# Opening stage: the destination one-hots of the first node tile move to the Vector engine, and the Scalar engine's start-up work is reordered

A Trainium2 kernel in raw Bass, reviewed for correctness before it was run.

## The reference

~~~python
import numpy as np
import jax
import jax.numpy as jnp
def _softmax(x, axis=-1):
    return jax.nn.softmax(x, axis=axis)
def _gelu(x):
    return jax.nn.gelu(x, approximate=True)
def _silu(x):
    return jax.nn.silu(x)
def _sigmoid(x):
    return jax.nn.sigmoid(x)
def _layernorm(x, axis=-1, eps=1e-05):
    m = jnp.mean(x, axis=axis, keepdims=True)
    v = jnp.var(x, axis=axis, keepdims=True)
    return (x - m) / jnp.sqrt(v + eps)
def _scatter_add(tgt, idx, src, axis=0):
    return tgt.at[idx].add(src)
def _segment_sum(src, seg, n):
    return jax.ops.segment_sum(src, seg, n)
kernel_name = 'mk_gnn_ffn_d2_gnn_r16_b27157'
def setup_inputs(seed: int=0):
    np.random.seed(seed)
    _w = jnp.asarray
    def _rec_inputs():
        import jax
        import jax.numpy as jnp
        _gk = jax.random.key(seed)
        x = -0.0003019 + 1 * jax.random.normal(jax.random.fold_in(_gk, 1), (1250, 1024), jnp.float32)
        src = jax.random.randint(jax.random.fold_in(_gk, 2), (20000,), 0, 1250, jnp.int32)
        dst = jax.random.randint(jax.random.fold_in(_gk, 3), (20000,), 0, 1250, jnp.int32)
        _o = jnp.argsort(dst, stable=True)
        src = src[_o]
        dst = dst[_o]
        return (x, src, dst)
    x, src, dst = _rec_inputs()
    def _L0_gnn_setup():
        import jax, jax.numpy as jnp
        import numpy as np
        N, IN_FEAT, OUT_FEAT, HEADS, E = (1250, 1024, 256, 4, 20000)
        NEG_SLOPE = 0.2
        key = jax.random.key(seed)
        k1, k2, k3, k4, k5, k6 = jax.random.split(key, 6)
        h = jax.random.normal(k1, (N, IN_FEAT), dtype=jnp.float32)
        src = jax.random.randint(k2, (E,), 0, N, dtype=jnp.int32)
        dst = jax.random.randint(k3, (E,), 0, N, dtype=jnp.int32)
        W = jax.random.normal(k4, (HEADS, IN_FEAT, OUT_FEAT), dtype=jnp.float32) * (1.0 / np.sqrt(IN_FEAT))
        a_l = jax.random.normal(k5, (HEADS, OUT_FEAT), dtype=jnp.float32) * (1.0 / np.sqrt(OUT_FEAT))
        a_r = jax.random.normal(k6, (HEADS, OUT_FEAT), dtype=jnp.float32) * (1.0 / np.sqrt(OUT_FEAT))
        return {'h': h, 'W': W, 'a_l': a_l, 'a_r': a_r, 'src': src, 'dst': dst}
    _L0_gnn_all = _L0_gnn_setup()
    _L0_gnn_in = {k: v for k, v in _L0_gnn_all.items() if k in ('W', 'a_l', 'a_r')}
    del _L0_gnn_all
    def _L0_ffn_setup():
        import jax, jax.numpy as jnp
        import numpy as np
        N_HEADS = 4
        RAILS = 64
        RAIL_W = 16
        MULT = 4
        N_EMBD = RAILS * RAIL_W
        B, T = (4, 128)
        key = jax.random.key(seed)
        k1, k2, k3, k4 = jax.random.split(key, 4)
        x = jax.random.normal(k1, (B, T, N_EMBD), dtype=jnp.float32)
        rail_maker = jax.random.normal(k2, (N_HEADS, RAILS, RAIL_W, RAIL_W), dtype=jnp.float32) * 0.02
        rail_up_proj = jax.random.normal(k3, (N_HEADS, RAILS, RAIL_W * MULT, RAIL_W), dtype=jnp.float32) * 0.02
        w_cproj = jax.random.normal(k4, (N_EMBD, N_EMBD * MULT * N_HEADS), dtype=jnp.float32) * 0.02
        return {'x': x, 'rail_maker': rail_maker, 'rail_up_proj': rail_up_proj, 'w_cproj': w_cproj}
    _L0_ffn_all = _L0_ffn_setup()
    _L0_ffn_in = {k: v for k, v in _L0_ffn_all.items() if k in ('rail_maker', 'rail_up_proj', 'w_cproj')}
    del _L0_ffn_all
    def _L1_gnn_setup():
        import jax, jax.numpy as jnp
        import numpy as np
        N = 1250
        E = 20000
        D_IN = 1024
        D_OUT = 1024
        key = jax.random.key(seed)
        k1, k2, k3, k4 = jax.random.split(key, 4)
        x = jax.random.normal(k1, (N, D_IN), dtype=jnp.float32)
        edge_index = jax.random.randint(k2, (2, E), 0, N, dtype=jnp.int64)
        W = jax.random.normal(k3, (D_OUT, D_IN), dtype=jnp.float32) * (1.0 / np.sqrt(D_IN))
        b = jax.random.normal(k4, (D_OUT,), dtype=jnp.float32) * 0.01
        return {'x': x, 'edge_index': edge_index, 'W': W, 'b': b}
    _L1_gnn_all = _L1_gnn_setup()
    _L1_gnn_in = {k: v for k, v in _L1_gnn_all.items() if k in ('W', 'b')}
    del _L1_gnn_all
    def _L1_ffn_setup():
        import jax, jax.numpy as jnp
        import numpy as np
        HIDDEN = 1024
        INTER = 256
        N_EXPERTS = 8
        def geglu(x, w1, w2, w3):
            return jax.nn.gelu(x @ w1, approximate=False) * (x @ w2) @ w3
        key = jax.random.key(seed)
        ks = jax.random.split(key, 8)
        s = 0.02
        x = jax.random.normal(ks[0], (2, 128, HIDDEN), dtype=jnp.float32)
        w1s = jax.random.normal(ks[1], (HIDDEN, INTER), dtype=jnp.float32) * s
        w2s = jax.random.normal(ks[2], (HIDDEN, INTER), dtype=jnp.float32) * s
        w3s = jax.random.normal(ks[3], (INTER, HIDDEN), dtype=jnp.float32) * s
        W1 = jax.random.normal(ks[4], (N_EXPERTS, HIDDEN, INTER), dtype=jnp.float32) * s
        W2 = jax.random.normal(ks[5], (N_EXPERTS, HIDDEN, INTER), dtype=jnp.float32) * s
        W3 = jax.random.normal(ks[6], (N_EXPERTS, INTER, HIDDEN), dtype=jnp.float32) * s
        Wg = jax.random.normal(ks[7], (HIDDEN, N_EXPERTS), dtype=jnp.float32) * s
        return {'x': x, 'w1s': w1s, 'w2s': w2s, 'w3s': w3s, 'W1': W1, 'W2': W2, 'W3': W3, 'Wg': Wg}
    _L1_ffn_all = _L1_ffn_setup()
    _L1_ffn_in = {k: v for k, v in _L1_ffn_all.items() if k in ('w1s', 'w2s', 'w3s', 'W1', 'W2', 'W3', 'Wg')}
    del _L1_ffn_all
    return {'x': x, 'src': src, 'dst': dst, 'L0_gnn_W': _L0_gnn_in['W'], 'L0_gnn_a_l': _L0_gnn_in['a_l'], 'L0_gnn_a_r': _L0_gnn_in['a_r'], 'L0_ffn_rail_maker': _L0_ffn_in['rail_maker'], 'L0_ffn_rail_up_proj': _L0_ffn_in['rail_up_proj'], 'L0_ffn_w_cproj': _L0_ffn_in['w_cproj'], 'L1_gnn_W': _L1_gnn_in['W'], 'L1_gnn_b': _L1_gnn_in['b'], 'L1_ffn_w1s': _L1_ffn_in['w1s'], 'L1_ffn_w2s': _L1_ffn_in['w2s'], 'L1_ffn_w3s': _L1_ffn_in['w3s'], 'L1_ffn_W1': _L1_ffn_in['W1'], 'L1_ffn_W2': _L1_ffn_in['W2'], 'L1_ffn_W3': _L1_ffn_in['W3'], 'L1_ffn_Wg': _L1_ffn_in['Wg']}
def reference(x, src, dst, L0_gnn_W, L0_gnn_a_l, L0_gnn_a_r, L0_ffn_rail_maker, L0_ffn_rail_up_proj, L0_ffn_w_cproj, L1_gnn_W, L1_gnn_b, L1_ffn_w1s, L1_ffn_w2s, L1_ffn_w3s, L1_ffn_W1, L1_ffn_W2, L1_ffn_W3, L1_ffn_Wg):
    import jax
    import jax.numpy as jnp
    def _L0_gnn_ref(h, W, a_l, a_r, src, dst):
        import jax, jax.numpy as jnp
        import numpy as np
        N, IN_FEAT, OUT_FEAT, HEADS, E = (1250, 1024, 256, 4, 20000)
        NEG_SLOPE = 0.2
        z = jnp.einsum('ni,hif->nhf', h, W)
        el = jnp.einsum('nhf,hf->nh', z, a_l)
        er = jnp.einsum('nhf,hf->nh', z, a_r)
        e = jax.nn.leaky_relu(el[src] + er[dst], NEG_SLOPE)
        m = jax.ops.segment_max(e, dst, num_segments=N)
        ex = jnp.exp(e - m[dst])
        s = jax.ops.segment_sum(ex, dst, num_segments=N)
        alpha = ex / s[dst]
        out = jax.ops.segment_sum(alpha[:, :, None] * z[src], dst, num_segments=N)
        return out.reshape(N, HEADS * OUT_FEAT)
    def _L0_ffn_ref(x, rail_maker, rail_up_proj, w_cproj):
        import jax, jax.numpy as jnp
        import numpy as np
        N_HEADS = 4
        RAILS = 64
        RAIL_W = 16
        MULT = 4
        N_EMBD = RAILS * RAIL_W
        B, T = (4, 128)
        b, t, _ = x.shape
        xr = x.reshape(b, t, RAILS, RAIL_W)
        y = jnp.einsum('btri,hrij->bthrj', xr, rail_maker)
        z = jnp.einsum('bthrj,hrkj->bthrk', y, rail_up_proj)
        h = jax.nn.gelu(z.reshape(b, t, -1), approximate=False)
        out = h @ w_cproj.T
        return out
    def _L1_gnn_ref(x, edge_index, W, b):
        import jax, jax.numpy as jnp
        import numpy as np
        N = 1250
        E = 20000
        D_IN = 1024
        D_OUT = 1024
        num_nodes = x.shape[0]
        self_idx = jnp.arange(num_nodes, dtype=edge_index.dtype)
        ei = jnp.concatenate([edge_index, jnp.stack([self_idx, self_idx], axis=0)], axis=1)
        row, col = (ei[0], ei[1])
        h = jnp.einsum('nd,od->no', x, W) + b
        deg = jnp.zeros((num_nodes,), dtype=h.dtype).at[row].add(1.0)
        deg_inv_sqrt = deg ** (-0.5)
        norm = deg_inv_sqrt[row] * deg_inv_sqrt[col]
        msg = norm[:, None] * h[col]
        out = jax.ops.segment_sum(msg, row, num_segments=num_nodes)
        return out
    def _L1_ffn_ref(x, w1s, w2s, w3s, W1, W2, W3, Wg):
        import jax, jax.numpy as jnp
        import numpy as np
        HIDDEN = 1024
        INTER = 256
        N_EXPERTS = 8
        def geglu(x, w1, w2, w3):
            return jax.nn.gelu(x @ w1, approximate=False) * (x @ w2) @ w3
        B, T, C = x.shape
        xf = x.reshape(-1, C)
        shared = geglu(xf, w1s, w2s, w3s)
        logits = xf @ Wg
        idx = jnp.argmax(logits, axis=-1)
        final = jnp.zeros_like(xf)
        for e in range(N_EXPERTS):
            y = geglu(xf, W1[e], W2[e], W3[e])
            final = final + jnp.where((idx == e)[:, None], y, 0.0)
        return (shared + final).reshape(B, T, C)
    edge_index = jnp.stack([src, dst])
    x = x + _L0_gnn_ref(_layernorm(x, axis=-1), L0_gnn_W, L0_gnn_a_l, L0_gnn_a_r, src, dst)
    x = x + _L0_ffn_ref(_layernorm(x, axis=-1)[None], L0_ffn_rail_maker, L0_ffn_rail_up_proj, L0_ffn_w_cproj)[0]
    x = x + _L1_gnn_ref(_layernorm(x, axis=-1), edge_index, L1_gnn_W, L1_gnn_b)
    x = x + _L1_ffn_ref(_layernorm(x, axis=-1)[None], L1_ffn_w1s, L1_ffn_w2s, L1_ffn_w3s, L1_ffn_W1, L1_ffn_W2, L1_ffn_W3, L1_ffn_Wg)[0]
    return x
_drawn_inputs = setup_inputs
def setup_inputs(seed=0):
    import zlib
    import numpy as np
    out = dict(_drawn_inputs(seed))
    spreads = {}
    factors = {'L0_ffn_rail_maker': 5.476,
     'L0_ffn_rail_up_proj': 5.202,
     'L0_ffn_w_cproj': 5.906,
     'L1_gnn_b': 4.796}
    for name, (base, spread) in spreads.items():
        noise = np.random.default_rng([zlib.crc32(name.encode()), seed]).standard_normal(out[name].shape)
        drawn = base * np.exp(spread * noise) if base else spread * noise
        out[name] = jnp.asarray(drawn.astype(out[name].dtype))
    for name, factor in factors.items():
        out[name] = (out[name] * factor).astype(out[name].dtype)
    return out
~~~

## The kernel before

This version passed the check below.

Parts that the change does not touch are left out, as marked.

~~~python
from contextlib import ExitStack
import concourse.bass as bass
from concourse import mybir
F32 = mybir.dt.float32
F32R = mybir.dt.float32r
F16 = mybir.dt.float16
I32 = mybir.dt.int32
U16 = mybir.dt.uint16
ALU = mybir.AluOpType
ACT = mybir.ActivationFunctionType
AX = mybir.AxisListType
NODES = 1250
DIM = 1024
EDGES = 20000
HEADS = 4
P = 125
TILES = NODES // P
CHUNKS = EDGES // P
GROUP = 4
GROUPS = CHUNKS // GROUP
HEAD_F = DIM // HEADS
KT = DIM // 128
BANK = 512
RAILS = 64
RAIL_W = 16
RAIL_UP = 64
PAIRS = RAILS // 2
EXPERTS = 8
INTER = 256
SLOT = 128
SLOTS = (NODES - EXPERTS) // SLOT + EXPERTS
SLOPE = 0.2
EPS = 1e-5
FAR = -1e30
TINY = 2.0 ** -90
EXPONENT = 0x7F800000
INVERT = 0x7F000000
XN_UP = 256.0
W_UP = 13
COMB_UP = 13
HID_UP = 5
H_UP = 14
WIDE = 112
LARGE = 2048
PICKS = 16
GATE_DOWN = 28
OUT_DOWN = 2.0 ** (GATE_DOWN - 2 * W_UP) / XN_UP
class Core:
# ... lines 49 to 51 left out
    def sb(self, name, shape, dt):
        return self.ctx.enter_context(self.nc.sbuf_tensor(f"{self.stage}_{name}", shape, dt))
    def ps(self, name, shape):
        return self.ctx.enter_context(self.nc.psum_tensor(f"{self.stage}_{name}", shape, F32))
    def sem(self, name):
        semaphore = self.nc.alloc_semaphore(f"{self.stage}_{name}")
# ... lines 58 to 67 left out
SPLIT = (("hi", "hi"), ("hi", "lo"), ("lo", "hi"))
def rows_to(queue, to, source, done):
    queue.dma_start(to[0:WIDE], source[0:WIDE]).then_inc(done, 16)
    queue.dma_start(to[WIDE:P], source[WIDE:P]).then_inc(done, 16)
def opening(nc, ident, room, counts, ct, cnt, deg, indeg, X_all, x, w, a_l, a_r, z_d, el, er, src, dst, maker, up, combs, scales, spare, eps):
    OCTETS = RAILS // 8
    LATE = 6
    X = X_all[0:P]
    with ExitStack() as ctx:
        c = Core(nc, ctx, "open")
        src_f, dst_f = c.sb("src_f", [P, 2 * CHUNKS], F32), c.sb("dst_f", [P, 2 * CHUNKS], F32)
        src_i, dst_i = c.sb("src_i", [P, CHUNKS], I32), c.sb("dst_i", [P, CHUNKS], I32)
        ends, ends_col = c.sb("ends", [P, 2 * GROUPS], F32), c.sb("ends_col", [2 * GROUPS, 1], F32)
        least_of = c.sb("least_of", [P, GROUPS], F32)
        iota_i = c.sb("iota_i", [P, NODES], I32)
        zeros_h = c.sb("zeros_h", [P, P], F16)
        iota_h = c.sb("iota_h", [P, NODES], F16)
        hot_src = [c.sb(f"hot_src{k}", [P, NODES], F16) for k in range(GROUP)]
        hot_dst = [c.sb(f"hot_dst{k}", [P, P], F16) for k in range(GROUP)]
        apart = [c.sb(f"apart{k}", [P, P], F16) for k in range(GROUP)]
        up_i, down_i = c.sb("up_i", [TILES, GROUPS], I32), c.sb("down_i", [TILES, GROUPS], I32)
        begin_i, before_i = c.sb("begin_i", [TILES, 1], I32), c.sb("before_i", [TILES, TILES], I32)
# ... lines 90 to 94 left out
        last, width = c.sb("last", [TILES, 1], F32), c.sb("width", [TILES, 1], F32)
        bounds = c.sb("bounds", [TILES, 3], I32)
        warm = c.sb("warm", [1, 1], F32)
        wz = c.sb("wz", [128, KT, DIM], F32)
# ... lines 99 to 127 left out
        ps_z = c.ps("ps_z", [P, 2, BANK])
        iotas, own_set, side_set, ident_zero, ident_set = [c.sem(n) for n in ("iotas", "own_set", "side_set", "ident_zero", "ident_set")]
        edges_in, weights_in, rows_in = c.sem("edges_in"), c.sem("weights_in"), c.sem("rows_in")
        x_in, wz_in = [c.sem(f"x_in{t}") for t in range(TILES)], [c.sem(f"wz_in{k}") for k in range(KT)]
        floats, ends_mine, ends_turned, ends_set, ends_out = [c.sem(n) for n in ("floats", "ends_mine", "ends_turned", "ends_set", "ends_out")]
        width_set, offset_out, warm_set = c.sem("width_set"), c.sem("offset_out"), c.sem("warm_set")
        step, bounds_out = c.sem("bound_step"), c.sem("bounds_out")
        spread_set, comb_sum, comb_set, peaks_set, tops_set = [c.sem(n) for n in ("spread_set", "comb_sum", "comb_set", "peaks_set", "tops_set")]
        scale_step, hi_set, lo_set = c.sem("scale_step"), c.sem("hi_set"), c.sem("lo_set")
        src_ready, dst_ready, apart_set, hot_used = c.sem("src_ready"), c.sem("dst_ready"), c.sem("apart_set"), c.sem("hot_used")
        counted, f_ready, u_ready = c.sem("counted"), c.sem("f_ready"), c.sem("u_ready")
        turned, tu_ready, u_stored = c.sem("turned"), c.sem("tu_ready"), c.sem("u_stored")
# ... lines 140 to 146 left out
        Z_UP = 14
        columns = [(0, BANK), (BANK, 2 * BANK), (2 * BANK, NODES)]
        def load_bounds(eng, t):
            first = eng.value_load(bounds[t:t + 1, 0:1], min_val=0, max_val=GROUPS - 1)
            groups = eng.value_load(bounds[t:t + 1, 1:2], min_val=1, max_val=GROUPS)
            done = eng.value_load(bounds[t:t + 1, 2:3], min_val=0, max_val=CHUNKS * TILES)
            return first, groups, done
        with nc.Block() as block:
            @block.sync
# ... lines 156 to 182 left out
            def _(pool):
                nc.gpsimd.memset(ident[:], 0.0).then_inc(ident_zero, 1)
                pool.wait_ge(ident_zero, 1)
                nc.gpsimd.affine_select(out=ident[:], in_=ident[:], compare_op=ALU.not_equal, fill=1.0, base=0,
                                        pattern=[[-1, 128]], channel_multiplier=1).then_inc(ident_set, 1)
                nc.gpsimd.iota(up_i[:], [[1, GROUPS]], base=1, channel_multiplier=0).then_inc(iotas, 1)
                nc.gpsimd.iota(down_i[:], [[-1, GROUPS]], base=GROUPS - 1, channel_multiplier=0).then_inc(iotas, 1)
                nc.gpsimd.iota(begin_i[:], [[0, 1]], base=0, channel_multiplier=P).then_inc(iotas, 1)
                nc.gpsimd.iota(before_i[:], [[1, TILES]], base=0, channel_multiplier=-1).then_inc(iotas, 1)
                nc.gpsimd.iota(iota_i[:], [[1, NODES]], base=0, channel_multiplier=0).then_inc(iotas, 1)
                nc.gpsimd.memset(zeros_h[:], 0.0).then_inc(iotas, 1)
                nc.gpsimd.memset(own_low[:], 1.0).then_inc(own_set, 1)
                pool.wait_ge(own_set, 1)
# ... lines 196 to 202 left out
                pool.wait_ge(w_summed, KT)
                nc.gpsimd.partition_all_reduce(w_tops[:, 0:KT], w_sums[:], 128, bass.bass_isa.ReduceOp.max).then_inc(w_tops_set, 1)
                for t in range(TILES):
                    if t == 0:
# ... lines 207 to 209 left out
                    if t == 0:
                        pool.wait_ge(peaks_set, OCTETS)
                        nc.gpsimd.partition_all_reduce(tops[:, 0:OCTETS], peaks[:], 128, bass.bass_isa.ReduceOp.max).then_inc(tops_set, 1)
            @block.vector
            def _(dve):
                nc.vector.memset(warm[:], 1.0).then_inc(warm_set, 1)
                nc.vector.memset(eps[:], EPS)
                nc.vector.memset(eps_down[:], EPS / XN_UP ** 2).then_inc(eps_set, 1)
                dve.wait_ge(iotas, 6)
                nc.vector.tensor_copy(up_to[:], up_i[:])
                nc.vector.tensor_copy(down_to[:], down_i[:])
                nc.vector.tensor_copy(begin[:], begin_i[:])
                nc.vector.tensor_scalar(before[:], before_i[:], 0.0, None, ALU.is_gt).then_inc(step, 1)
                dve.wait_ge(edges_in, 32)
                nc.vector.tensor_copy(dst_f[:, 0:CHUNKS], dst_i[:]).then_inc(floats, 1)
                nc.vector.tensor_copy(src_f[:, 0:CHUNKS], src_i[:])
                dve.wait_ge(floats, 1)
                by_group = dst_f[:, 0:CHUNKS].rearrange("p (g c) -> p g c", c=GROUP)
                nc.vector.tensor_reduce(least_of[:], by_group, AX.X, ALU.min).then_inc(floats, 1)
                nc.vector.tensor_reduce(ends[:, 0:GROUPS], by_group, AX.X, ALU.max)
                dve.wait_ge(floats, 2)
                nc.vector.tensor_scalar(ends[:, GROUPS:2 * GROUPS], least_of[:], -1.0, None, ALU.mult).then_inc(ends_mine, 1)
                nc.vector.tensor_copy(iota_h[:], iota_i[:]).then_inc(iotas, 1)
                dve.wait_ge(ends_turned, 1)
                nc.vector.tensor_reduce(ends_col[:], ps_z[0:2 * GROUPS, 0, 0:P], AX.X, ALU.max).then_inc(ends_set, 1)
# ... lines 235 to 246 left out
                dve.wait_ge(step, 5)
                nc.vector.tensor_scalar(low[:], low1[:], -1.0, float(GROUPS - 1), ALU.mult, ALU.add).then_inc(step, 1)
                dve.wait_ge(step, 6)
                nc.vector.scalar_tensor_tensor(last[:], low[:], 1.0, high[:], ALU.add, ALU.max).then_inc(step, 1)
                dve.wait_ge(step, 7)
                nc.vector.tensor_tensor(width[:], last[:], low[:], ALU.subtract).then_inc(width_set, 1)
                nc.vector.tensor_copy(bounds[:, 0:1], low[:])
                dve.wait_ge(width_set, 1)
                nc.vector.tensor_copy(bounds[:, 1:2], width[:])
                dve.wait_ge(offset_out, 1)
                nc.vector.tensor_scalar(bounds[:, 2:3], ps_z[0:TILES, 1, 128:129], float(GROUP), None, ALU.mult).then_inc(bounds_out, 1)
                dve.wait_ge(own_set, 3)
                nc.vector.tensor_reduce(side[:], own[:, :, 0].rearrange("p (a b) -> p b a", b=2), AX.X,
                                        ALU.add).then_inc(side_set, 1)
                def stats(n, lo, hi):
                    for t in range(lo, hi):
                        dve.wait_ge(x_in[t], 32)
                        st = row_stats(nc, stat, X, t)
                    st.then_inc(stat_set, 1)
                    dve.wait_ge(stat_set, 2 * n + 1)
                    for t in range(lo, hi):
                        ag = nc.vector.bn_aggr(mean_var[:, t, :], stat[:, t, :, :])
                    ag.then_inc(stat_set, 1)
                def spread(n, lo, hi):
                    dve.wait_ge(std_set, n + 1)
                    nc.vector.reciprocal(rstd[:, lo:hi], std[:, lo:hi]).then_inc(rstd_set, 1)
                    dve.wait_ge(rstd_set, n + 1)
                def normalise(t):
                    if t >= 1:
                        dve.wait_ge(x_turned, t)
                    nc.vector.tensor_scalar(xn[:], X[:, t, :], mean_var[:, t, 0:1], rstd[:, t:t + 1],
                                            ALU.subtract, ALU.mult).then_inc(xn_set, 1)
                def hots(t):
                    first, groups, done = load_bounds(dve, t)
                    with dve.Fori(0, groups) as g:
                        for k in range(GROUP):
                            dve.wait_ge(hot_used, done + g * GROUP + (k + 1))
                            nc.vector.tensor_scalar(hot_src[k][:], iota_h[:], src_f[:, bass.ds((first + g) * GROUP + k, 1)],
                                                    None, ALU.is_equal).then_inc(src_ready, 1)
                def comb_peaks():
                    for o in range(OCTETS):
                        dve.wait_ge(comb_set, o + 1)
                        nc.vector.tensor_reduce(peaks[:, o:o + 1], comb[:, o, :], AX.X, ALU.max,
                                                apply_absolute_value=True).then_inc(peaks_set, 1)
                def comb_scales():
                    dve.wait_ge(tops_set, 2)
                    nc.vector.tensor_reduce(peak[:], tops[:], AX.X, ALU.max).then_inc(scale_step, 1)
                    dve.wait_ge(scale_step, 1)
                    nc.vector.tensor_scalar(two[:], peak[:].bitcast(I32), EXPONENT, None, ALU.bitwise_and).then_inc(scale_step, 1)
                    dve.wait_ge(scale_step, 2)
                    nc.vector.tensor_scalar(up_scale[:], two[:], -1.0, float(INVERT + (COMB_UP << 23)), ALU.mult,
                                            ALU.add).then_inc(scale_step, 1)
                    nc.vector.tensor_scalar(hid_scale[:], two[:], -1.0, float(INVERT + (HID_UP << 23)), ALU.mult, ALU.add)
                    nc.vector.tensor_scalar(scales["gelu"][:], two[:].bitcast(F32), 2.0 ** -COMB_UP / XN_UP, None, ALU.mult)
                    nc.vector.tensor_scalar(scales["out"][:], two[:].bitcast(F32), 2.0 ** -(HID_UP + W_UP), None,
                                            ALU.mult).then_inc(scale_step, 1)
                    dve.wait_ge(scale_step, 4)
                    nc.vector.tensor_copy(scales["hidden"][:], hid_scale[:].bitcast(F32))
                def comb_lo():
                    dve.wait_ge(hi_set, 1)
                    nc.vector.scalar_tensor_tensor(combs["lo"][:].rearrange("p o h f -> p (o h f)"),
                                                   comb.rearrange("p o f -> p (o f)"), up_scale[:, 0:1].bitcast(F32),
                                                   combs["hi"][:].rearrange("p o h f -> p (o h f)"), ALU.mult,
                                                   ALU.subtract).then_inc(lo_set, 1)
                def w_scales():
                    dve.wait_ge(w_tops_set, 2)
                    nc.vector.tensor_reduce(w_peak[:], w_tops[:], AX.X, ALU.max).then_inc(w_step, 1)
                    dve.wait_ge(w_step, 1)
                    nc.vector.tensor_scalar(w_two[:], w_peak[:].bitcast(I32), EXPONENT, None, ALU.bitwise_and).then_inc(w_step, 1)
                    dve.wait_ge(w_step, 2)
                    nc.vector.tensor_scalar(w_up[:], w_two[:], -1.0, float(INVERT + (Z_UP << 23)), ALU.mult, ALU.add).then_inc(w_step, 1)
                    nc.vector.tensor_scalar(z_down[:], w_two[:].bitcast(F32), 2.0 ** -Z_UP / XN_UP, None, ALU.mult).then_inc(w_step, 1)
                    dve.wait_ge(w_step, 4)
                def w_lo(k):
                    dve.wait_ge(w_hi_set, k + 1)
                    nc.vector.scalar_tensor_tensor(wz_of[k]["lo"], wz[:, k, :], w_up[:, 0:1].bitcast(F32), wz_of[k]["hi"],
                                                   ALU.mult, ALU.subtract).then_inc(w_lo_set, 1)
                def x_lo(n):
                    for h in range(2):
# ... lines 326 to 329 left out
                def dots(t, half):
# ... lines 331 to 340 left out
                    dot.then_inc(dots_set, 1)
                dve.wait_ge(bounds_out, 1)
                hots(0)
                stats(0, 0, 2)
# ... lines 345 to 385 left out
            def _(pe):
# ... lines 387 to 428 left out
                def turn_counts(t):
# ... lines 430 to 435 left out
                    mm.then_inc(turned, 1)
                pe.sem_inc(hot_used, GROUP)
                pe.wait_ge(ident_set, 1)
                pe.wait_ge(ends_mine, 1)
# ... lines 440 to 444 left out
                nc.tensor.matmul(ps_z[0:TILES, 1, 128:129], before[:], width[:], start=True, stop=True).then_inc(offset_out, 1)
                pe.wait_ge(bounds_out, 1)
                pe.wait_ge(iotas, 7)
                for t in range(TILES):
                    first, groups, done = load_bounds(pe, t)
                    if t >= 1:
                        pe.wait_ge(f_ready, t)
                    for a, b in columns:
                        nc.tensor.matmul(ps_count[:, a:b], zeros_h[:], iota_h[:, a:b], start=True, stop=False)
                    with pe.Fori(0, groups) as g:
                        for k in range(GROUP):
                            pe.wait_ge(src_ready, done + g * GROUP + (k + 1))
                            pe.wait_ge(dst_ready, done + g * GROUP + (k + 2))
                            for a, b in columns:
                                mm = nc.tensor.matmul(ps_count[:, a:b], hot_dst[k][:], hot_src[k][:, a:b],
                                                      start=False, stop=False)
                            mm.then_inc(hot_used, 1)
                    for a, _ in columns:
                        mm = nc.tensor.matmul(ps_count[:, a:a + 1], zeros_h[:], iota_h[:, a:a + 1], start=False, stop=True)
                    mm.then_inc(counted, 1)
                    if t == 0:
                        combine()
                        pe.wait_ge(comb_set, OCTETS)
                        turn(0)
                        first_z()
                        turn_counts(0)
                    else:
                        if t + 1 < TILES:
                            turn(t + 1)
                        half_z(t, 0)
                        turn_counts(t)
                        half_z(t, 1)
            @block.scalar
            def _(act):
                def root(n, lo, hi):
                    act.wait_ge(stat_set, 2 * n + 2)
                    nc.scalar.activation(std[:, lo:hi], mean_var[:, lo:hi, 1], ACT.Sqrt, bias=eps_down[:],
                                         scale=XN_UP ** -2).then_inc(std_set, 1)
                def w_sum(k):
                    act.wait_ge(wz_in[k], 16)
                    if k >= 2:
                        act.wait_ge(w_summed, k - 1)
                    nc.scalar.activation(w_junk[k % 2], wz[:, k, :], ACT.Abs, accum_out=w_sums[:, k:k + 1]).then_inc(w_summed, 1)
                def w_hi(k):
                    if k >= 2:
                        act.wait_ge(w_lo_set, k - 1)
                    nc.scalar.activation(wz_of[k]["hi"], wz[:, k, :], ACT.Copy, scale=w_up[:, 0:1].bitcast(F32)).then_inc(w_hi_set, 1)
                def x_hi(n):
                    act.wait_ge(x_turned, n + 1)
                    if n >= 2:
                        act.wait_ge(z_sum, 2 * n - 2)
                    for h in range(2):
                        nc.scalar.copy(xt_of[n % 2]["hi"][:, 4 * h:4 * h + 4, :],
                                       ps_t[:, h, :].rearrange("p (k f) -> p k f", f=128)[:, :, 0:P]).then_inc(xt_hi_set, 1)
                def dst_hots(t):
                    first, groups, done = load_bounds(act, t)
                    with act.Fori(0, groups) as g:
                        act.wait_ge(dst_ready, done + g * GROUP + 1)
                        for k in range(GROUP):
                            nc.scalar.activation(apart[k][:], iota_h[:, t * P:(t + 1) * P], ACT.Abs,
                                                 bias=dst_f[:, bass.ds((first + g) * GROUP + k, 1)], scale=-1.0).then_inc(apart_set, 1)
                        for k in range(GROUP):
                            act.wait_ge(apart_set, done + g * GROUP + (k + 1))
                            act.wait_ge(hot_used, done + g * GROUP + (k + 1))
                            nc.scalar.activation(hot_dst[k][:], apart[k][:], ACT.Relu, bias=1.0, scale=-1.0).then_inc(dst_ready, 1)
                def z_copy(t, half):
                    act.wait_ge(z_sum, 2 * t + half + 1)
                    if t >= 1:
                        act.wait_ge(z_stored, 32 * t)
                        act.wait_ge(dots_set, 2 * t - 1 + half)
                    nc.scalar.activation(z[:, half * BANK:(half + 1) * BANK], ps_z[:, half, :], ACT.Copy,
                                         scale=z_down[0:P, 0:1]).then_inc(z_set, 1)
                def count_turned(t):
                    act.wait_ge(turned, t + 1)
                    for j in range(TILES):
                        cp = nc.scalar.activation(ct[:, j, t * P:(t + 1) * P], ps_t[0:P, j // 4, (j % 4) * P:(j % 4 + 1) * P],
                                                  ACT.Copy, accum_out=deg_part[:, t, j:j + 1])
                    cp.then_inc(tu_ready, 1)
                act.wait_ge(warm_set, 1)
                act.wait_ge(eps_set, 1)
                nc.scalar.activation(warm[:], warm[:], ACT.Sqrt)
                act.wait_ge(weights_in, 32)
                act.wait_ge(side_set, 1)
                for b in range(2):
                    up_of = nc.scalar.activation(upb[:, :, b, :], up_c.rearrange("p o (h k) -> p (o h) k", h=HEADS), ACT.Copy,
                                                 scale=side[:, b:b + 1])
                up_of.then_inc(spread_set, 1)
                for r in range(8):
                    mk_of = nc.scalar.activation(mk[:, :, r, :], mk_c.rearrange("p o (h i) -> p (o h) i", h=HEADS), ACT.Copy,
                                                 scale=own[:, r, 0:1])
                mk_of.then_inc(spread_set, 1)
                act.sem_inc(dst_ready, 1)
                act.wait_ge(bounds_out, 1)
                act.wait_ge(iotas, 7)
                for t in range(TILES):
                    dst_hots(t)
                    if t == 0:
                        for k in range(4):
                            w_sum(k)
                    act.wait_ge(counted, t + 1)
                    if t >= 1:
                        act.wait_ge(u_ready, t)
                        act.wait_ge(turned, t)
                    nc.scalar.activation(count_f, ps_count[:, 0:NODES], ACT.Copy, accum_out=indeg[:, t:t + 1]).then_inc(f_ready, 1)
                    if t == 0:
                        for o in range(OCTETS):
                            act.wait_ge(comb_sum, o + 1)
                            nc.scalar.copy(comb[:, o, :], ps_t[:, o % 3, :]).then_inc(comb_set, 1)
                            if o == 2:
                                root(0, 0, 2)
                            if o % 2:
                                w_sum(4 + o // 2)
                        x_hi(0)
                        act.wait_ge(w_step, 4)
                        for k in range(KT):
                            if k == 6:
                                root(1, 2, 3)
                            w_hi(k)
                            if k == 5:
                                x_hi(1)
                    elif t + 1 < TILES:
                        x_hi(t + 1)
                    if t == 1:
                        root(2, 3, LATE)
                    if t == 4:
                        root(3, LATE, TILES)
                    if t >= 2:
                        z_copy(t - 1, 1)
                    if t == 2:
                        act.wait_ge(scale_step, 3)
                        nc.scalar.activation(combs["hi"][:].rearrange("p o h f -> p (o h f)"), comb.rearrange("p o f -> p (o f)"),
                                             ACT.Copy, scale=up_scale[:, 0:1].bitcast(F32)).then_inc(hi_set, 1)
                    z_copy(t, 0)
                    if t == 0:
                        z_copy(t, 1)
                    count_turned(t)
                z_copy(TILES - 1, 1)
def attention(nc, X, ident, ct, cnt, z_d, el, er, deg, dis, stat_parts, spare, mean_var, std, rstd, rstd_up, eps, ps, rows_d):
    HALF_T = TILES // 2
    HALF = HALF_T * P
    ZW = HEAD_F + 1
    DEEP = 4
    TAKE_LAG = 3
    BANKS = 8
    with ExitStack() as ctx:
# ... lines 590 to 692 left out
        STEPS = len(body)
# ... lines 694 to 809 left out
def rails(nc, X, mean_var, rstd, rstd_up, ident, combs, scales, cproj, stat_parts, w_land, row, next_scales, w_next, bias, std, eps, rooms, xt_d, ps):
    W = 2 * P
    K4 = HEADS
    OCTETS = RAILS // 8
    HALF_T = TILES // 2
    WN = HALF_T * P
    UNITS = PAIRS // 2
    STAGES = 5
    PIECES = (slice(0, W), slice(W, WN))
    SOURCE_A = ("a11", "a11", "a21", "a11", "a22", "a11", "a12")
    SOURCE_W = ("b11", "b22", "b12", "b11", "b11", "b22", "b21")
    SCALE = (0, 1, 1, 1, 2, 1, 2)
    BLOCK = {"a11": (0, 0), "a12": (1, 0), "a21": (0, 1), "a22": (1, 1)}
    AT = {"b11": (0, 0), "b12": (0, 1), "b21": (1, 0), "b22": (1, 1)}
    HIDDEN = {1: "a12", 4: "a21", 5: "a11", 6: "a22"}
    PARTS = ((0, 0, 2), (2, 4, 5), (0, 2, 4))
    TOP = {"b12": 0, "b11": 1, "b22": 2, "b21": 3}
    END = UNITS - 1
    END_A = ("a21", "a22", "a21", "a22", "a11", "a12", "a11", "a12")
    END_W = ("b12", "b11", "b22", "b21", "b22", "b21", "b12", "b11")
    END_AT = {"b12": (0, 1), "b11": (1, 1), "b22": (0, 0), "b21": (1, 0)}
    END_SCALE = (0, 0, 1, 1, 1, 1, 0, 0)
    A_TURN = (0, 1, 0, 1, 2, 3, 2, 3)
    W_TURN = (0, 1, 2, 3, 2, 3, 4, 5)
    with ExitStack() as ctx:
# ... lines 835 to 899 left out
        with nc.Block() as block:
            @block.sync
            def _(sp):
# ... lines 903 to 908 left out
                def x_store(t):
# ... lines 910 to 912 left out
                    sp.dma_start(xt_d[1, :, t], stage[t % STAGES]["lo"].rearrange("p o f -> p (o f)")).then_inc(stored[t % STAGES], 16)
                def comb_load(b, octet, quarter, done=None):
                    rows = slice(quarter * 32, quarter * 32 + 32)
                    for q in range(4):
                        part = "lo" if q >= 2 else "hi"
                        sp.dma_start(cm[b][32 * q:32 * q + 32, :, :], combs[part][rows, octet, :, :])\
                          .then_inc(xs_in[b] if done is None else done, 16)
                def x_half(half, done):
                    for q in range(4):
                        sp.dma_start(xs[0][32 * q:32 * q + 32, half * WN:(half + 1) * WN].rearrange("p (t f) -> p t f", t=HALF_T),
                                     xt_d[q % 2, 0:32, half * HALF_T:(half + 1) * HALF_T, 0:P]).then_inc(done, 16)
                def x_load(b, octet, quarter):
                    for q in range(4):
# ... lines 926 to 978 left out
            def _(pool):
                def spread_top(name, u):
                    pool.wait_ge(summed, 4 * u + TOP[name] + 1)
                    pool.sem_inc(pool_tick, 1)
                    nc.gpsimd.partition_all_reduce(tops[:, TOP[name]:TOP[name] + 1], sums[:, TOP[name]:TOP[name] + 1], 128,
                                                   bass.bass_isa.ReduceOp.max).then_inc(top_set, 1)
                for name in ("b12", "b11", "b22"):
                    spread_top(name, 0)
# ... lines 987 to 998 left out
                pool.wait_ge(next_peaks_set, KT + 1)
                nc.gpsimd.partition_all_reduce(next_tops[:, 0:KT + 1], next_peaks[:], 128, bass.bass_isa.ReduceOp.max)\
                    .then_inc(next_tops_set, 1)
            @block.scalar
            def _(act):
                def x_hi(t):
# ... lines 1005 to 1007 left out
                    nc.scalar.copy(by_four(stage[t % STAGES]["hi"]), turned(t)).then_inc(xt_hi_set, 1)
                def w_sum(name, u, spent, free):
                    act.wait_ge(w_in[name], 32 * u + 16 if name == "b22" else 16 * u + 16)
                    if free is not None:
# ... lines 1012 to 1077 left out
                for t in range(TILES - 1):
# ... lines 1079 to 1084 left out
                    if t == 3:
                        w_sum("b12", 0, "a12", None)
                    if t == 5:
                        w_sum("b11", 0, "a12", None)
                    if t == 7:
                        w_sum("b22", 0, "a12", None)
                w_hi(0, 0, 0)
                gelu("a11", 0, 0, None, None)
# ... lines 1093 to 1100 left out
                def body(u, b, left):
                    for q in range(7):
# ... lines 1103 to 1117 left out
                        if q == 0:
                            w_sum("b21", u, "a12", 14 * u + 2)
                        if q == 1:
                            for j in range(3):
# ... lines 1122 to 1151 left out
            def _(dve):
# ... lines 1153 to 1227 left out
                def end_take(p, a, b):
# ... lines 1229 to 1232 left out
                    nc.vector.scalar_tensor_tensor(to, ps[0:P, a:b, :], out_scale[0:P, k:k + 1], to, ALU.mult,
                                                   ALU.add).then_inc(acc_used, 1)
                def join(to, extra, done):
                    if done:
                        dve.wait_ge(joined, done)
                    nc.vector.tensor_tensor(to, to, extra, ALU.add).then_inc(joined, 1)
                def a_lo(u, q, b, piece):
# ... lines 1240 to 1567 left out
def graph_layer(nc, X, mean_var, rstd, ident, w_land, w_part, row, scales, counts, dis, indeg, combs, stat_parts, std, eps,
                own, own_scales, Wg, w1s, w2s, w3s):
    RING = 3
    HALF_T = TILES // 2
    ORDER = list(range(HALF_T, TILES)) + list(range(HALF_T))
    with ExitStack() as ctx:
# ... lines 1574 to 1600 left out
        SHARED = ("w1", "wg", "w2", "w3")
# ... lines 1602 to 1625 left out
        with nc.Block() as block:
# ... lines 1627 to 1634 left out
            def _(pool):
                nc.gpsimd.iota(order_i[:], [[-1, TILES], [1, TILES]], base=0, channel_multiplier=0).then_inc(iotas, 1)
                nc.gpsimd.iota(place_i[:], [[1, PICKS]], base=0, channel_multiplier=0).then_inc(iotas, 1)
                nc.gpsimd.iota(node_i[:], [[P, TILES]], base=1, channel_multiplier=1).then_inc(iotas, 1)
                nc.gpsimd.memset(ones[:], 1.0).then_inc(ones_set, 1)
                pool.wait_ge(ones_set, 1)
                nc.gpsimd.affine_select(out=upper[:], in_=ones[:], compare_op=ALU.is_gt, fill=0.0, base=0,
                                        pattern=[[1, P]], channel_multiplier=-1).then_inc(upper_set, 1)
                nc.gpsimd.iota(column_i[:], [[1, NODES]], base=0, channel_multiplier=0).then_inc(iotas, 1)
                nc.gpsimd.memset(big_u[:], 0.0).then_inc(big_blank, 1)
                pool.wait_ge(big_blank, 1)
# ... lines 1646 to 1650 left out
                pool.wait_ge(own_peaks_set, 4)
                nc.gpsimd.partition_all_reduce(own_tops[:], own_peaks[:], 128, bass.bass_isa.ReduceOp.max).then_inc(own_tops_set, 1)
            @block.scalar
            def _(act):
# ... lines 1655 to 1710 left out
            def _(dve):
# ... lines 1712 to 1729 left out
                def flags():
                    dve.wait_ge(iotas, 3)
                    nc.vector.tensor_copy(order[:], order_i[:])
                    nc.vector.tensor_copy(place[:], place_i[:])
# ... lines 1734 to 1740 left out
                def picks():
                    dve.wait_ge(ranked, 1)
                    nc.vector.tensor_tensor(in_place[:], bc(place[:], [P, TILES, PICKS], 1),
                                            bc(ps_z[2][:, 0:TILES], [P, TILES, PICKS], 2), ALU.is_equal).then_inc(flag_set, 1)
                    dve.wait_ge(flag_set, 4)
                    nc.vector.tensor_tensor(pick[:], in_place[:], bc(flag[:], [P, TILES, PICKS], 2), ALU.mult).then_inc(pick_set, 1)
                def large_rows():
                    dve.wait_ge(large_sum, 1)
                    sums = ps_z[2][0:PICKS, BANK:BANK + 1]
                    nc.vector.tensor_scalar(nobody[:], sums, 0.0, float(2 * NODES), ALU.is_equal, ALU.mult).then_inc(flag_set, 1)
                    dve.wait_ge(flag_set, 5)
                    nc.vector.scalar_tensor_tensor(large_f[:], sums, -1.0, nobody[:], ALU.add, ALU.add).then_inc(flag_set, 1)
                    dve.wait_ge(flag_set, 6)
                    nc.vector.tensor_copy(large[:], large_f[:]).then_inc(large_set, 1)
                def big_rows():
                    dve.wait_ge(big_in, 16)
                    dve.wait_ge(iotas, 4)
                    nc.vector.scalar_tensor_tensor(big[:], column_i[:], large_f[:, 0:1], big_u[:], ALU.is_equal,
                                                   ALU.add).then_inc(big_set, 1)
# ... lines 1760 to 1936 left out
def experts(nc, X, mean_var, rstd, ident, own_w1g, own_w2, own_w3, own_scales, W1, W2, W3, xn_d, out):
    TE = [P, TILES, EXPERTS]
    RING = 3
    XN = 3
    with ExitStack() as ctx:
# ... lines 1942 to 1996 left out
        UNITS = TILES + SLOTS
        with nc.Block() as block:
# ... lines 1999 to 2112 left out
            def _(dve):
# ... lines 2114 to 2184 left out
                chain(nc.vector.tensor_reduce(best_key[:], key[:], AX.X, ALU.max))
                nc.vector.tensor_tensor(hot[:], key[:], bc(best_key[:], TE, 2), ALU.is_equal).then_inc(hot_set, 1)
                g_lo(TILES - 1)
                own_out(0)
# ... lines 2189 to 2215 left out
                nc.vector.tensor_tensor(in_lane[:], bc(lane[:], [P, TILES, SLOT], 1), bc(low[:], [P, TILES, SLOT], 2),
                                        ALU.is_equal).then_inc(put_set, 1)
                own_out(2)
                dve.wait_ge(placed, 1)
# ... lines 2220 to 2338 left out
def program(nc, out, x, src, dst, W0, a_l, a_r, maker, up, cproj, W1g, b1g, w1s, w2s, w3s, W1, W2, W3, Wg):
    Core.spent.clear()
    def scratch(name, shape, dt=F32):
        return nc.dram_tensor(name, shape, dt, kind="Internal").ap()
# ... lines 2343 to 2347 left out
    with ExitStack() as ctx:
        keep = Core(nc, ctx, "keep")
        X_all = keep.sb("X", [128, TILES, DIM], F32)
        X = X_all[0:P]
# ... lines 2352 to 2397 left out
def kernel(x, src, dst, L0_gnn_W, L0_gnn_a_l, L0_gnn_a_r, L0_ffn_rail_maker, L0_ffn_rail_up_proj, L0_ffn_w_cproj,
# ... lines 2399 to 2420 left out
    args = {name: nc.dram_tensor(name, a.shape, mybir.dt.from_np(a.dtype), kind="ExternalInput").ap()
            for name, a in laid.items()}
    out = nc.dram_tensor("out", (NODES, DIM), F32, kind="ExternalOutput").ap()
# ... lines 2424 to 2427 left out
~~~

## The change

Tile 0's destination one-hots are now built on the Vector engine, next to the source one-hots, with one `is_equal` each instead of the Scalar engine's Abs and Relu pair. The Scalar engine is then free to run the first four `w_sum` reductions while the counts of tile 0 accumulate. From tile 1 on the Scalar engine builds the destination one-hots as before. Its `apart_set` waits are rebased by tile 1's offset, because `apart_set` no longer advances during tile 0.

~~~diff
--- before.py
+++ after.py
@@ -282,8 +282,12 @@
                         for k in range(GROUP):
                             dve.wait_ge(hot_used, done + g * GROUP + (k + 1))
                             nc.vector.tensor_scalar(hot_src[k][:], iota_h[:], src_f[:, bass.ds((first + g) * GROUP + k, 1)],
                                                     None, ALU.is_equal).then_inc(src_ready, 1)
+                            if t == 0:
+                                nc.vector.tensor_scalar(hot_dst[k][:], iota_h[:, 0:P],
+                                                        dst_f[:, bass.ds((first + g) * GROUP + k, 1)], None,
+                                                        ALU.is_equal).then_inc(dst_ready, 1)
                 def comb_peaks():
                     for o in range(OCTETS):
                         dve.wait_ge(comb_set, o + 1)
                         nc.vector.tensor_reduce(peaks[:, o:o + 1], comb[:, o, :], AX.X, ALU.max,
@@ -497,15 +501,16 @@
                         nc.scalar.copy(xt_of[n % 2]["hi"][:, 4 * h:4 * h + 4, :],
                                        ps_t[:, h, :].rearrange("p (k f) -> p k f", f=128)[:, :, 0:P]).then_inc(xt_hi_set, 1)
                 def dst_hots(t):
                     first, groups, done = load_bounds(act, t)
+                    here = done - act.value_load(bounds[1:2, 2:3], min_val=0, max_val=CHUNKS * TILES)
                     with act.Fori(0, groups) as g:
                         act.wait_ge(dst_ready, done + g * GROUP + 1)
                         for k in range(GROUP):
                             nc.scalar.activation(apart[k][:], iota_h[:, t * P:(t + 1) * P], ACT.Abs,
                                                  bias=dst_f[:, bass.ds((first + g) * GROUP + k, 1)], scale=-1.0).then_inc(apart_set, 1)
                         for k in range(GROUP):
-                            act.wait_ge(apart_set, done + g * GROUP + (k + 1))
+                            act.wait_ge(apart_set, here + g * GROUP + (k + 1))
                             act.wait_ge(hot_used, done + g * GROUP + (k + 1))
                             nc.scalar.activation(hot_dst[k][:], apart[k][:], ACT.Relu, bias=1.0, scale=-1.0).then_inc(dst_ready, 1)
                 def z_copy(t, half):
                     act.wait_ge(z_sum, 2 * t + half + 1)
@@ -533,15 +538,13 @@
                     mk_of = nc.scalar.activation(mk[:, :, r, :], mk_c.rearrange("p o (h i) -> p (o h) i", h=HEADS), ACT.Copy,
                                                  scale=own[:, r, 0:1])
                 mk_of.then_inc(spread_set, 1)
                 act.sem_inc(dst_ready, 1)
-                act.wait_ge(bounds_out, 1)
-                act.wait_ge(iotas, 7)
+                for k in range(4):
+                    w_sum(k)
                 for t in range(TILES):
-                    dst_hots(t)
-                    if t == 0:
-                        for k in range(4):
-                            w_sum(k)
+                    if t >= 1:
+                        dst_hots(t)
                     act.wait_ge(counted, t + 1)
                     if t >= 1:
                         act.wait_ge(u_ready, t)
                         act.wait_ge(turned, t)
~~~

## The check

The check is the build for the chip, then a run in the instruction-level simulator with its race detector on. The run must end, and the outputs must be finite and agree with the reference within bounds. The ways it can end:

A. it passes
B. a data race: two accesses to the same memory (SBUF, PSUM or DRAM) that nothing orders, a PSUM bank conflict among them
C. a semaphore race: a wait that different increments can meet, or an increment or clear that is not ordered with a wait and can change what the wait sees
D. deadlock or hang: instructions wait on each other for ever, whether the build finds the cycle, the simulator stops, or the run times out
E. NaN or inf turns up in an output or on the way
F. wrong values: finite, but they differ from the reference by more than the check allows
G. a read of memory that was never written or still holds another tile's data, or an access out of bounds
H. the build refuses the kernel: no space, an operand or instruction that the hardware rules do not allow, or a check of the builder such as low-precision accumulation
I. the chip stops the program with an error

## The review, before the run

**Values of the new one-hot.** `hot_dst[k]` is `iota_h[:, 0:P] == dst_f[...]`, which for tile 0 equals `relu(1 - |iota - dst|)`. Indices up to 1249 are exact in fp16. The output is [P, P] fp16, as before. Safe.

**`hot_dst[k]` reuse.** The DVE write follows `dve.wait_ge(hot_used, done + g * GROUP + (k + 1))`. With `pe.sem_inc(hot_used, GROUP)`, trip g=1, k=0 needs 5, so PE's chunk 0 has finished. ACT first writes `hot_dst` at t=1, after `counted` ≥ 1 and its own `hot_used` wait. DVE to PE to ACT is a closed chain. Safe.

**`apart_set`.** It starts at zero in tile 1. `bounds[1,2]` is GROUP times tile 0's width, so `here` is 0 at t=1 and later the sum over tiles 1..t-1. Counts agree. The static range of `here` reaches below zero and one more register is loaded per tile, so a builder complaint is a small risk.

**Removed ACT waits.** ACT first reads `bounds`, `iota_h` and `dst_f` at t=1. By then it has waited on `counted`, and PE waited on `bounds_out` and `iotas` 7 before that. Safe through PE.

**`w_sum(0..3)` earlier.** Each waits on `wz_in[k]`, and `w_junk` is guarded by `w_summed`. The start is already behind `side_set`, so DVE's bounds work is done. The placement of `w_junk` is not shown, so an alias with a tile-0 buffer is a small residual risk.

**`dst_ready` totals.** Tile 0 contributes one ACT `sem_inc` plus 4·groups DVE increments. PE's last tile-0 wait is `(groups-1)*4 + 3 + 2 = 4·groups + 1`, exactly everything. ACT's t=1 wait, `done + 1`, is the same total. No deadlock: DVE may run four chunks ahead, and `act.sem_inc(dst_ready, 1)` needs only `weights_in`, `side_set` and earlier start-up work.

**`dst_ready` ordering: the place that deserves the least trust.** Until now every increment came from ACT, so the `+1` always preceded the one-hot increments. Now the `+1` still comes from ACT, while tile 0's other increments come from DVE.

Nothing orders the two. DVE raises `side_set`, waits on its own `bounds_out` and enters `hots(0)`. ACT, after `side_set`, still has two `upb` and eight `mk` activations before its `sem_inc`. No DVE wait in `hots(0)` depends on ACT; its only wait is on `hot_used`, which is pre-credited with 4.

PE's first wait is `dst_ready >= 2`. It can be met by ACT's `+1` and DVE's first increment, or by DVE's first two with ACT's still outstanding. The waits for 3 and 4 have the same choice. With at least two groups, the wait for 5 also has it, since PE's first chunk frees DVE for a fifth increment. Only the final tile-0 wait needs every increment.

The data are right either way. A value of k+2 implies at least k+1 DVE increments, and `src_ready` orders PE behind DVE as well. The arithmetic therefore survives, and no data race on `hot_dst` follows. But two engines raise one semaphore concurrently, and a waiter sits at an intermediate value that different sets of increments satisfy. That is a semaphore race in form, which a strict detector reports whatever the data. The other visible semaphores either keep one incrementing engine or, like `iotas` 6 to 7, put a wait between the two.

Closing it would take the `+1` from DVE before `hots(0)`, or a wait that makes DVE start after ACT's `sem_inc`.

**Chances.** A 28%, B 4%, C 54%, D 3%, E 1%, F 2%, G 1%, H 6%, I 1%.

Forecast: C

## The result

The version failed with a semaphore race.

~~~text
SemaphoreRace: PE (I-1402) waits for semaphore $145 open_dst_ready >= 2, which can be met by Activation (I-2905) (incremented it to 1), DVE (I-288) (incremented it to 2) and also by DVE (I-288) (incremented it to 2), DVE (I-301) (incremented it to 3): on hardware the wait may pass after either.
~~~

## The repair

A later version passed the same check. Against the failing version:

~~~diff
--- before.py
+++ after.py
@@ -337,18 +337,19 @@
                     if t or half:
                         dve.wait_ge(dots_set, 2 * t + half)
                     dve.wait_ge(z_set, 2 * t + half + 1)
                     for h in (2 * half, 2 * half + 1):
                         f = slice(h * HEAD_F, (h + 1) * HEAD_F)
                         for side_of, to in enumerate((el, er)):
                             dot = nc.vector.tensor_tensor_reduce(mixed[:, side_of, h, :], z[:, f], rows[0:P, side_of, f],
                                                                  1.0, 0.0, ALU.mult, ALU.add, to[:, t, h:h + 1])
                     dot.then_inc(dots_set, 1)
+                dve.sem_inc(dst_ready, 1)
                 dve.wait_ge(bounds_out, 1)
                 hots(0)
                 stats(0, 0, 2)
                 spread(0, 0, 2)
                 normalise(0)
                 comb_peaks()
                 stats(1, 2, 3)
                 w_scales()
                 x_lo(0)
@@ -496,26 +497,25 @@
                 def x_hi(n):
                     act.wait_ge(x_turned, n + 1)
                     if n >= 2:
                         act.wait_ge(z_sum, 2 * n - 2)
                     for h in range(2):
                         nc.scalar.copy(xt_of[n % 2]["hi"][:, 4 * h:4 * h + 4, :],
                                        ps_t[:, h, :].rearrange("p (k f) -> p k f", f=128)[:, :, 0:P]).then_inc(xt_hi_set, 1)
                 def dst_hots(t):
                     first, groups, done = load_bounds(act, t)
-                    here = done - act.value_load(bounds[1:2, 2:3], min_val=0, max_val=CHUNKS * TILES)
                     with act.Fori(0, groups) as g:
                         act.wait_ge(dst_ready, done + g * GROUP + 1)
                         for k in range(GROUP):
                             nc.scalar.activation(apart[k][:], iota_h[:, t * P:(t + 1) * P], ACT.Abs,
                                                  bias=dst_f[:, bass.ds((first + g) * GROUP + k, 1)], scale=-1.0).then_inc(apart_set, 1)
                         for k in range(GROUP):
-                            act.wait_ge(apart_set, here + g * GROUP + (k + 1))
+                            act.wait_ge(apart_set, done + g * GROUP + (k + 1))
                             act.wait_ge(hot_used, done + g * GROUP + (k + 1))
                             nc.scalar.activation(hot_dst[k][:], apart[k][:], ACT.Relu, bias=1.0, scale=-1.0).then_inc(dst_ready, 1)
                 def z_copy(t, half):
                     act.wait_ge(z_sum, 2 * t + half + 1)
                     if t >= 1:
                         act.wait_ge(z_stored, 32 * t)
                         act.wait_ge(dots_set, 2 * t - 1 + half)
                     nc.scalar.activation(z[:, half * BANK:(half + 1) * BANK], ps_z[:, half, :], ACT.Copy,
                                          scale=z_down[0:P, 0:1]).then_inc(z_set, 1)
@@ -532,19 +532,22 @@
                 act.wait_ge(side_set, 1)
                 for b in range(2):
                     up_of = nc.scalar.activation(upb[:, :, b, :], up_c.rearrange("p o (h k) -> p (o h) k", h=HEADS), ACT.Copy,
                                                  scale=side[:, b:b + 1])
                 up_of.then_inc(spread_set, 1)
                 for r in range(8):
                     mk_of = nc.scalar.activation(mk[:, :, r, :], mk_c.rearrange("p o (h i) -> p (o h) i", h=HEADS), ACT.Copy,
                                                  scale=own[:, r, 0:1])
                 mk_of.then_inc(spread_set, 1)
-                act.sem_inc(dst_ready, 1)
+                act.wait_ge(bounds_out, 1)
+                first, groups, done = load_bounds(act, 0)
+                with act.Fori(0, groups):
+                    act.sem_inc(apart_set, GROUP)
                 for k in range(4):
                     w_sum(k)
                 for t in range(TILES):
                     if t >= 1:
                         dst_hots(t)
                     act.wait_ge(counted, t + 1)
                     if t >= 1:
                         act.wait_ge(u_ready, t)
                         act.wait_ge(turned, t)
~~~

## Which parts matter

Each of these was run through the same check:

- only the part of the repair at lines 346 to 346 (from `dve.wait_ge(bounds_out, 1)`) of the failing version: failed with a semaphore race, as before
- only the part of the repair at lines 512 to 512 (from `act.wait_ge(apart_set, here + g * GROUP + (k + 1))`) of the failing version: failed with a semaphore race, as before
- only the part of the repair at lines 541 to 541 (from `act.sem_inc(dst_ready, 1)`) of the failing version: deadlocked ("DeadlockException: Deadlock detected! / simulate(): machine quiescent with 28 timeline(s) still parked — deadlock: /   core 0 I-1423: parked on DeviceAcquire { device: Engine { engine: PE, component: WAIT_STAGE }, role: OTHER, parts: DeviceParts { mask: 65535, mode: 0 } }")
- the repair without its part at lines 346 to 346 (from `dve.wait_ge(bounds_out, 1)`) of the failing version: deadlocked ("DeadlockException: Deadlock detected! / simulate(): machine quiescent with 28 timeline(s) still parked — deadlock: /   core 0 I-1423: parked on DeviceAcquire { device: Engine { engine: PE, component: WAIT_STAGE }, role: OTHER, parts: DeviceParts { mask: 65535, mode: 0 } }")
- the repair without its part at lines 505 to 505 (from `here = done - act.value_load(bounds[1:2, 2:3], min_val=0, max_val=CHUN`) of the failing version: passed the check
- the repair without its part at lines 541 to 541 (from `act.sem_inc(dst_ready, 1)`) of the failing version: failed with a semaphore race, as before

## Why

The fault is in who raises `dst_ready` during tile 0. The change adds `.then_inc(dst_ready, 1)` to the new `hot_dst[k]` instruction on DVE, but the start credit `act.sem_inc(dst_ready, 1)` stays on the Scalar engine. In the version before, both came from ACT, so program order put the credit first.

Nothing replaces that order. After `side_set`, ACT still has the `upb` and `mk` activations to issue before its `sem_inc`. DVE goes on to `hots(0)`, whose only wait inside the loop is on `hot_used`. PE pre-credits that semaphore with `pe.sem_inc(hot_used, GROUP)`, so DVE can raise `dst_ready` several times with ACT's credit still outstanding.

For tile 0 `done` is 0, because `before` counts only earlier tiles. PE's wait at g = 0, k = 0 is therefore `done + g * GROUP + (k + 2)` = 2, the value in the message. In the simulated order ACT brought the semaphore to 1 and I-288 on DVE brought it to 2. The tool names the other set as well: I-288 and I-301, both DVE, with no ACT increment. Two sets satisfy one wait, so the detector reports a semaphore race.

Two parts of the repair remove it together:
- `dve.sem_inc(dst_ready, 1)` is placed before `hots(0)`.
- `act.sem_inc(dst_ready, 1)` is taken away, in the part at line 541.

All tile-0 increments then come from DVE in program order. ACT first raises `dst_ready` in `dst_hots(1)`, after its wait on `counted`.

The runs confirm that both are needed. With only the DVE credit, or with the repair lacking the part at 541, ACT's increment stays and the race is reported as before. With only the part at 541, or with the repair lacking the DVE credit, the program deadlocks.

The arithmetic of that deadlock is as follows. DVE gives 4·groups increments in tile 0. PE's last chunk waits for (groups − 1)·4 + 3 + 2 = 4·groups + 1. That wait stands before PE's increment of `counted`. ACT's next increments of `dst_ready` stand after `act.wait_ge(counted, t + 1)` at t = 0. So PE waits for one more `dst_ready`, and ACT waits for `counted`, which in the lines shown PE alone raises. The tool shows PE's I-1423 parked at the engine's wait stage and names no semaphore; that the last chunk's wait holds it is inferred from the counts.

The repair makes each wait value stand for one set of increments. The data was already ordered: a `dst_ready` of k + 2 in the first group implies at least k + 1 DVE increments. So the repair restores an exact protocol and, by these counts, corrects no wrong value.

The `apart_set` lines belong to a separate account. The part at 541 also credits `apart_set` with GROUP per group of tile 0, and line 512 returns the wait from `here` to `done`. With that credit in place, the wait must include tile 0's offset. Line 512 alone left the race as before. Line 505 only deletes `here`; keeping it passes.

No run keeps the failing version's `here` accounting and moves only the credit. By the code that account looks consistent, so moving the one `sem_inc` from ACT to DVE may be the smallest repair; not run.

## On a chip

By the code's own counts it should do no harm on a chip. Whichever increments meet PE's wait, enough of them are DVE's that `hot_dst[k]` is complete, and the last tile-0 wait needs every increment. This rests on the arithmetic of the shown lines; no chip run is shown.

## The review in hindsight

The review was right. The step that decided it compared incrementing engines before and after the change: "Now the `+1` still comes from ACT, while tile 0's other increments come from DVE." It then checked that nothing in `hots(0)` waits for ACT and listed both sets for PE's wait of 2. The message names those same sets. The first of its two suggested closings, the `+1` from DVE before `hots(0)`, is how the repair that passed closes the race: DVE gives the credit and ACT's increment is gone.

One supporting remark is loose: "`src_ready` orders PE behind DVE as well." In `hots`, the `src_ready` increment of chunk k belongs to the instruction before the `hot_dst[k]` write, so it does not show that `hot_dst[k]` is finished. The count of `dst_ready` carries that argument alone, and it is enough.

The 28% left for a pass fits the review's finding that the data was safe. The semaphore-race report turns on which increments can meet a wait, not on the data.

## What to carry to other kernels

When work that raises a semaphore moves to another engine, list every increment of that semaphore, start credits included, and ask which engine now issues each. A credit left on the old engine with no order against the new increments can let different sets meet one wait, and the checker refused this here although, by the counts, the data was safe. Move the credit rather than copy or drop it: in the runs, keeping the old one still raced, and dropping it without a replacement deadlocked, by the counts one increment short. After the move, recount every wait on that semaphore and check what orders the old engine's later increments behind the new ones.
